# A change to a kernel

A Trainium2 kernel in raw Bass. Each change is traced through the code before it is run; then its result is given, and at the end why.

## The inputs

From the reference program:

~~~python
kernel_name = 'mk_hybrid_d1_jaxref_r8_9882a5'
~~~

The reference program's inputs, by name, type and shape:

~~~text
L0_attn_a_x: float32 [2, 1024, 512]
L0_attn_a_Wq: float32 [512, 512]
L0_attn_a_bq: float32 [512]
L0_attn_a_Wk: float32 [512, 512]
L0_attn_a_bk: float32 [512]
L0_attn_a_Wv: float32 [512, 512]
L0_attn_a_bv: float32 [512]
L0_attn_a_Wo: float32 [512, 512]
L0_attn_a_bo: float32 [512]
L0_attn_b_w_gate: float32 [1376, 512]
L0_attn_b_w_up: float32 [1376, 512]
L0_attn_b_w_down: float32 [512, 1376]
L0_ffn_gate_w: int32 [512, 1792]
L0_ffn_gate_z: int32 [4, 1792]
L0_ffn_gate_s: float32 [4, 1792]
L0_ffn_up_w: int32 [512, 1792]
L0_ffn_up_z: int32 [4, 1792]
L0_ffn_up_s: float32 [4, 1792]
L0_ffn_down_w: int32 [1792, 512]
L0_ffn_down_z: int32 [14, 512]
L0_ffn_down_s: float32 [14, 512]
~~~

## The kernel

This version passes the check below. Parts that the changes do not touch are left out, as marked.

~~~python
import concourse.bass as bass
from concourse import mybir
from contextlib import ExitStack
from dataclasses import dataclass, field
F32 = mybir.dt.float32
F16 = mybir.dt.float16
BF16 = mybir.dt.bfloat16
I32 = mybir.dt.int32
ALU = mybir.AluOpType
ACT = mybir.ActivationFunctionType
AX = mybir.AxisListType
P = 128
B, L, D = 2, 1024, 512
NTOK = B * L
H, HD = 32, 16
KB = D // P
I_FFN = 1792
JB = I_FFN // P
I_TK = 1376
TKC = 4
TKW = I_TK // TKC
TKB = -(-I_TK // P)
KZERO = int(0.5 * I_TK)
EPS = 1e-5
XS = 2.0 ** 11
WS = 2.0 ** 10
QS = 4.0
OS = 2.0 ** 6
HS = 2.0 ** 4
ONES = QS * QS
MASKED = -1.0e30
SCALE = 0.25 / (QS * QS)
def wait(eng, sem, value):
    if isinstance(value, int) and value <= 0:
        return
    eng.wait_ge(sem, value)
def hold_regs(eng, name):
    return [eng.alloc_register(f"{name}_wait{i}") for i in range(3)]
def wait_held(eng, regs, *pairs):
    held = []
    for reg, (sem, value) in zip(regs, pairs):
        if isinstance(value, int):
            held.append((sem, value))
        else:
            eng.reg_mov(reg, value)
            held.append((sem, eng.snap(reg)))
    for sem, value in held:
        wait(eng, sem, value)
def first_then_loop(eng, n, peeled=1):
    for i in range(min(peeled, n)):
        yield i
    if n > peeled:
        with eng.Fori(peeled, n) as i:
            yield i
def is_first(i):
    return isinstance(i, int) and i == 0
def build(nc, x, WqT, bq, WkT, bk, WvT, bv, WoT, bo, wgT, wuT, wdT,
          gate_w, gate_z, gate_s, up_w, up_z, up_s, down_w, down_z, down_s, out):
    dram = lambda name, shape, dt: nc.dram_tensor(name, shape, dt, kind="Internal").ap()
# ... lines 60 to 66 left out
    with ExitStack() as keep:
        sbk = lambda n, s, d: keep.enter_context(nc.sbuf_tensor(n, s, d))
# ... lines 69 to 77 left out
def phase_project(nc, x, WqT, bq, WkT, bk, WvT, bv,
                  gate_w, gate_z, gate_s, up_w, up_z, up_s, ident, w_gate, w_up, q_scr, k_scr, v_scr):
    NCH, TPC = 4, 4
    CW = NTOK // NCH
    SPC = 2 * KB + TPC
    QK_SLOTS = 2 * KB
    with ExitStack() as ctx:
        sb = lambda n, s, d: ctx.enter_context(nc.sbuf_tensor(n, s, d))
        pb = lambda n, s, d: ctx.enter_context(nc.psum_tensor(n, s, d))
        sem = lambda n: ctx.enter_context(nc.semaphore(n))
# ... lines 88 to 94 left out
        stats = sb("stats", [P, TPC, 6], F32)
# ... lines 96 to 102 left out
        PW = I_FFN // 2
# ... lines 104 to 145 left out
        NPIECE = len(pieces)
        SLOTS = NCH * SPC
# ... lines 148 to 150 left out
        RSTD_AT, XN_AT = 2, 4
        block = ctx.enter_context(nc.Block())
        def load_x(queue, c):
            wait(queue, xn_ok, TPC * (c - 1))
            queue.dma_start(xin[:, c % 2, :, :], x[c * CW:(c + 1) * CW, :].rearrange("(t p) d -> p t d", p=P)
                            ).then_inc(x_in[c % 2], 16)
        @block.sync
        def _(sp):
            def load_piece(n):
                i = n % 3
                wsrc, zsrc, ssrc, view, _dst = pieces[n]
                wait(sp, dq_lo, n - 2)
                sp.dma_start(view(dq_w, i), wsrc).then_inc(dq_in[i], 16)
                sp.dma_start(view(dq_z, i), zsrc).then_inc(dq_in[i], 16)
                sp.dma_start(view(dq_s, i), ssrc).then_inc(dq_in[i], 16)
# ... lines 166 to 186 left out
            def rstd_chunk(c):
                pool.wait_ge(mv_ok, TPC * (c + 1))
                nc.gpsimd.tensor_scalar(rstd[:, :], mv[:, :, 1], EPS, XS ** -2, ALU.add, ALU.mult).then_inc(ve_ok, 1)
                pool.wait_ge(ve_ok, c + 1)
                nc.gpsimd.tensor_tensor(rstd[:, :], rstd[:, :], neghalf[:, 0:1].broadcast_to([P, TPC]), ALU.pow
                                        ).then_inc(rs_ok, 1)
# ... lines 193 to 203 left out
        def _(act):
            def xt_hi(c, t):
                act.wait_ge(tr_ok, TPC * c + t + 1)
                if t == 0:
                    wait(act, mm_ok, SPC * (c - 1))
                nc.scalar.activation(xT[c % 2][:, 0, :, t * P:(t + 1) * P], ptr[t % 2][:, :, :], ACT.Copy
                                     ).then_inc(xh_ok, 1)
            def weight_hi(m):
                act.wait_ge(w_in[m], 16)
                nc.scalar.activation(wqkv[:, m, 0, :, :], w_raw[:, m % 2, :, :], ACT.Copy, scale=WS).then_inc(w_hi, 1)
            def store_qk(n):
                c, u = n // QK_SLOTS, n % QK_SLOTS
                act.wait_ge(qkl_ok, n + 1)
                act.dma_start((q_scr, k_scr)[u // KB][(u % KB) * P:(u % KB + 1) * P, :, c * CW:(c + 1) * CW], qk_h[:, u % 2, :, :]).then_inc(qk_st[u % 2], 16)
            def store_v(n):
                act.wait_ge(vf_ok, n + 1)
                act.dma_start(v_scr[n * P:(n + 1) * P, :], v_f[:, n % 2, :]).then_inc(v_st[n % 2], 16)
# ... lines 221 to 255 left out
        def _(dve):
            def tile_stats(c, t):
                if t == 0:
                    if c:
                        dve.wait_ge(x_in[c % 2], 16 * ((c + 1) // 2))
                    wait(dve, xn_ok, TPC * c)
                if c == 0:
                    dve.wait_ge(x0_in[t], 16)
                nc.vector.bn_stats(stats[:, t, :], xin[:, c % 2, t, :]).then_inc(st_ok, 1)
            def moments(c):
                for t in range(TPC):
                    dve.wait_ge(st_ok, TPC * c + t + 1)
                    if t == 0:
                        wait(dve, rs_ok, c)
                    nc.vector.bn_aggr(mv[:, t, :], stats[:, t, :]).then_inc(mv_ok, 1)
            def normalise(c, t):
                dve.wait_ge(rs_ok, c + 1)
                wait(dve, tr_ok, TPC * c + t - 1)
                nc.vector.tensor_scalar(xn[:, t % 2, :], xin[:, c % 2, t, :], mv[:, t, 0:1], rstd[:, t:t + 1],
                                        ALU.subtract, ALU.mult).then_inc(xn_ok, 1)
            def xt_lo(c, t):
                dve.wait_ge(xh_ok, TPC * c + t + 1)
                nc.vector.tensor_tensor(xT[c % 2][:, 1, :, t * P:(t + 1) * P], ptr[t % 2][:, :, :],
                                        xT[c % 2][:, 0, :, t * P:(t + 1) * P], ALU.subtract).then_inc(xl_ok, 1)
            def weight_lo(m):
                dve.wait_ge(w_hi, m + 1)
                nc.vector.scalar_tensor_tensor(out=wqkv[:, m, 1, :, :], in0=w_raw[:, m % 2, :, :], scalar=WS,
                                               in1=wqkv[:, m, 0, :, :], op0=ALU.mult, op1=ALU.subtract).then_inc(w_lo, 1)
            def piece_mul(n):
                view = pieces[n][3]
                dve.wait_ge(dq_sub, n + 1)
                nc.vector.scalar_tensor_tensor(out=view(dq_s, n % 3), in0=view(dq_w, n % 3), scalar=WS,
                                               in1=view(dq_s, n % 3), op0=ALU.mult, op1=ALU.mult).then_inc(dq_mul, 1)
            def piece_lo(n):
                view, dst = pieces[n][3], pieces[n][4]
                dve.wait_ge(dq_hi, n + 1)
                nc.vector.tensor_tensor(dst[1], view(dq_s, n % 3), dst[0], ALU.subtract).then_inc(dq_lo, 1)
# ... lines 293 to 302 left out
            dve.wait_ge(b_in, 48)
            nc.vector.tensor_scalar(bias_qk[:, :, :], bias_raw[:, :, :], QS, None, ALU.mult).then_inc(b_ok, 1)
            weight_lo(1)
            weight_lo(2)
# ... lines 307 to 339 left out
            def transposes(c, t):
                pe.wait_ge(xn_ok, TPC * c + t + 1)
                wait(pe, xl_ok, TPC * c + t - 1)
                for k in range(KB):
                    tr = nc.tensor.transpose(ptr[t % 2][:, k, :], xn[:, t % 2, k * P:(k + 1) * P], ident[:, :])
                tr.then_inc(tr_ok, 1)
# ... lines 346 to 370 left out
def phase_attend(nc, ident, q_scr, k_scr, v_scr, o_scr, down_w, down_z, down_s, w_down, wgT, wuT, wdT, wgu_scr, wd_scr):
    QH = 4
    NQ = B * H // QH
    GPB = H // QH
    QR = QH * HD
    NB = L // P
    KR = 4 * HD
    BANK = 512
# ... lines 379 to 392 left out
    HALF = NB // 2
    assert N1 % 2 == 0 and N2 % 2 == 0
    with ExitStack() as ctx:
        sb = lambda n, s, d: ctx.enter_context(nc.sbuf_tensor(n, s, d))
        pb = lambda n, s, d: ctx.enter_context(nc.psum_tensor(n, s, d))
        sem = lambda n: ctx.enter_context(nc.semaphore(n))
        Q = [sb(f"Q{i}", [KR + 1, QH, L], F16) for i in range(2)]
        K = [sb(f"K{i}", [KR + 1, QH, L], F16) for i in range(2)]
        V = [sb(f"V{i}", [P, NB, QR], F32) for i in range(2)]
# ... lines 402 to 419 left out
        JH, DW = JB // 2, D // 4
# ... lines 421 to 461 left out
        NTK = len(tk_pieces)
        block = ctx.enter_context(nc.Block())
        QK_DMAS = 16 * 7
        order = attend_order(units1, units2, NB, QH, BANK)
# ... lines 466 to 485 left out
            def load_v(n, h, i):
                b, g = n // GPB, n % GPB
                wait_held(sp, regs, (va_ok, n - 1))
                v = v_scr[bass.ds(b * L, L), bass.ds(g * QR, QR)].rearrange("(n p) d -> p n d", p=P)
                sp.dma_start(V[i][:, :, :], v).then_inc(v_in[i], 16)
            def maxima_row(n, i):
                wait_held(sp, regs, (r1_ok, (N1 + 1) * (n + 1)))
                sp.dma_start(Q[i][KR:KR + 1, :, :].rearrange("o j t -> o (j t)"), mxT[:, :]).then_inc(m_in[i], 16)
            def store(n, h, i):
                b, g = n // GPB, n % GPB
                wait_held(sp, regs, (no_ok, n + 1))
                o = o_scr[bass.ds(b * L, L), bass.ds(g * QR, QR)].rearrange("(n p) d -> p n d", p=P)
                sp.dma_start(o, o_st[i][:, :, :].rearrange("p (n j) d -> p n (j d)", n=NB)).then_inc(o_out[i], 16)
# ... lines 499 to 503 left out
            def slot(n, h, i):
                load_qk(n + 2, h + 1, i, 0)
                maxima_row(n + 1, 1 - i)
                load_qk(n + 2, h + 1, i, 1)
                load_v(n + 2, h + 1, i)
                store(n, h, i)
# ... lines 510 to 520 left out
        def _(pool):
# ... lines 522 to 537 left out
            def beside_ones(n, h, i):
                wait_held(pool, regs, (v_in[i], 16 * (h + 1)), (av_ok, NB * (n - 1)))
                nc.gpsimd.tensor_tensor(Va[i][:, :, :, 0:HD], V[i][:, :, :].rearrange("p n (j d) -> p n j d", j=QH),
                                        Va[i][:, :, :, HD:2 * HD], ALU.mult).then_inc(va_ok, 1)
            def load_weights(m):
                rows, width, src, _stores = tk_pieces[m]
                wait(pool, tk_lo, m - 1)
                pool.dma_start(tk_raw[0:rows, m % 2, 0:width], src).then_inc(tk_in[m % 2], 16)
            def split_weights(m):
# ... lines 547 to 550 left out
                wait(pool, tk_st[m % 2], 32 * (m // 2))
                nc.gpsimd.tensor_scalar(raw, raw, WS, None, ALU.mult).then_inc(tk_up, 1)
                pool.wait_ge(tk_up, m + 1)
                nc.gpsimd.tensor_copy(hi, raw).then_inc(tk_hi, 1)
# ... lines 555 to 561 left out
            def load_down(m):
                j0, d0 = down_pieces[m]
                rows, cols = slice(j0, j0 + JH), slice(d0, d0 + DW)
                wait(pool, dq_step, 5 * m)
                pool.dma_start(dq_w[:, :, :], down_w[j0 * P:(j0 + JH) * P, cols].rearrange("(j p) d -> p j d", p=P)
                               ).then_inc(dq_in, 16)
                pool.dma_start(dq_z[:, :, :], down_z[rows, cols].unsqueeze(0).broadcast_to([P, JH, DW])
                               ).then_inc(dq_in, 16)
                pool.dma_start(dq_s[:, :, :], down_s[rows, cols].unsqueeze(0).broadcast_to([P, JH, DW])
                               ).then_inc(dq_in, 16)
            def split_down(m):
# ... lines 573 to 576 left out
                pool.wait_ge(dq_step, 5 * m + 1)
                nc.gpsimd.tensor_scalar(dq_t[:, :, :], dq_w[:, :, :], WS, None, ALU.mult).then_inc(dq_step, 1)
                pool.wait_ge(dq_step, 5 * m + 2)
                nc.gpsimd.tensor_tensor(dq_t[:, :, :], dq_t[:, :, :], dq_s[:, :, :], ALU.mult).then_inc(dq_step, 1)
# ... lines 581 to 598 left out
        def _(pe):
# ... lines 600 to 616 left out
            def maxima_transpose(n):
                pe.wait_ge(mx_ok, n + 1)
                nc.tensor.transpose(s1[0][0:QH * NB, 0:P], mx[:, :, :].rearrange("p j n -> p (j n)"), ident[:, :]
                                    ).then_inc(s1_ok, 1)
# ... lines 621 to 649 left out
            def output_transpose(n):
                pe.wait_ge(oc_ok, n + 1)
                for qb in range(NB):
                    tr = nc.tensor.transpose(po[:, qb * P:(qb + 1) * P], oT[:, qb * P:(qb + 1) * P], ident[:, :])
                tr.then_inc(ot_ok, 1)
            def slot(n, h, i, first=False, last=False):
                hn = h + 1 if i else h
                for kind, a, b in order:
# ... lines 658 to 681 left out
        def _(act):
            nc.scalar.preload_act_table(ACT.Exp)
            def copy_out(n):
                act.wait_ge(av_ok, NB * (n + 1))
                act.wait_ge(ot_ok, n)
                nc.scalar.activation(oT[:, :], po[:, :], ACT.Copy).then_inc(oc_ok, 1)
            def exp(n, u):
                j0, j1, kb = units2[u]
                if j0 == 0:
                    wait(act, av_ok, NB * n + kb - 1)
                act.wait_ge(s2_ok, N2 * n + u + 1)
                w = L - kb * P
                scores = s2[u % 2][:, :].rearrange("p (j q) -> p j q", j=j1 - j0)[:, :, 0:w]
                nc.scalar.activation(pr[:, kb % 2, j0:j1, 0:w], scores, ACT.Exp, scale=SCALE).then_inc(e2_ok, 1)
            def slot(n, first=False):
                for kind, a, b in order:
                    if kind == "shifted":
                        exp(n, a)
                    elif kind == "products before" and not first:
                        copy_out(n - 1)
# ... lines 702 to 706 left out
        def _(dve):
            def maxima(n, h, i, u):
                j0, j1, qb, k0, w = units1[u]
                dve.wait_ge(s1_ok, (N1 + 1) * n + u + 1)
                dst = mx[:, j0:j1, qb] if k0 == 0 else mx2[:, j0:j1, qb - HALF]
                nc.vector.tensor_reduce(dst, s1[u % 2][:, 0:(j1 - j0) * w].rearrange("p (j k) -> p j k", k=w),
                                        AX.X, ALU.max).then_inc(r1_ok, 1)
            def maxima_end(n, h, i):
                dve.wait_ge(r1_ok, (N1 + 1) * n + N1)
                nc.vector.tensor_tensor(mx[:, :, HALF:NB], mx[:, :, HALF:NB], mx2[:, :, :], ALU.max).then_inc(mx_ok, 1)
                dve.wait_ge(s1_ok, (N1 + 1) * (n + 1))
                hp, ip = (h, 0) if i else (h - 1, 1)
                wait(dve, m_in[1 - i], 16 * (h if i == 0 else h + 1))
                nc.vector.tensor_scalar(mxT[:, :], s1[0][0:QH * NB, 0:P], -1.0 / ONES, None, ALU.mult).then_inc(r1_ok, 1)
            def divide(n, h, i):
                dve.wait_ge(ot_ok, n + 1)
                dve.wait_ge(no_ok, n)
                o = po[:, :].rearrange("p (g c) -> p g c", c=2 * HD)
                nc.vector.reciprocal(rec[:, :], o[:, :, HD]).then_inc(rc_ok, 1)
                dve.wait_ge(rc_ok, n + 1)
                dve.wait_ge(o_out[i], 16 * h)
                nc.vector.tensor_tensor(o_st[i][:, :, :], o[:, :, 0:HD],
                                        rec[:, :].unsqueeze(2).broadcast_to([P, NB * QH, HD]), ALU.mult
                                        ).then_inc(no_ok, 1)
            for u in range(N1):
                maxima(0, 0, 0, u)
            maxima_end(0, 0, 0)
            def slot(n, h, i, first=False):
                hn = h + 1 if i else h
                for kind, a, b in order:
                    if kind == "maxima":
                        maxima(n + 1, hn, 1 - i, a)
                    elif kind == "output before" and not first:
                        divide(n - 1, h if i else h - 1, 1 - i)
                    elif kind == "maxima end":
                        maxima_end(n + 1, hn, 1 - i)
# ... lines 743 to 748 left out
def attend_order(units1, units2, NB, QH, BANK):
    HOP = 80
    LEAD = 300
    NS = 3
    L = NB * P
# ... lines 754 to 756 left out
    for _slot in range(NS):
        order = []
# ... lines 759 to 822 left out
def phase_output(nc, x, WoT, bo, ident, o_scr, x1_scr):
    NT = NTOK // P
    with ExitStack() as ctx:
        sb = lambda n, s, d: ctx.enter_context(nc.sbuf_tensor(n, s, d))
        pb = lambda n, s, d: ctx.enter_context(nc.psum_tensor(n, s, d))
        sem = lambda n: ctx.enter_context(nc.semaphore(n))
# ... lines 829 to 833 left out
        X = sb("cX", [P, NT, D], F32)
# ... lines 835 to 851 left out
        def _(sp):
            regs = hold_regs(sp, "sp_c")
            for t in first_then_loop(sp, NT // 2):
                for i in range(2):
                    wait_held(sp, regs, (tr_ok, 2 * t + i - 1))
                    sp.dma_start(o_in[:, i, :], o_scr[bass.ds((2 * t + i) * P, P), :]).then_inc(o_ld[i], 16)
        @block.gpsimd
        def _(pool):
            def load_x(n):
                wait(pool, tr_ok, 2 * (n - 2) + 1)
                pool.dma_start(X[:, 2 * n:2 * n + 2, :], x[2 * n * P:(2 * n + 2) * P, :].rearrange("(t p) d -> p t d", p=P)
                               ).then_inc(x_ld[n % 2], 16)
# ... lines 864 to 874 left out
            def transposes(t, h, i):
                pe.wait_ge(o_ld[i], 16 * (h + 1))
                wait(pe, lo_ok, t - 1)
                for k in range(KB):
                    tr = nc.tensor.transpose(ptr[i][:, k, :], o_in[:, i, k * P:(k + 1) * P], ident[:, :])
                tr.then_inc(tr_ok, 1)
            def product(t, i):
                pe.wait_ge(lo_ok, t + 1)
                wait(pe, x_ok, t - 1)
                ops = [(a, k, b) for k in range(KB) for a, b in ((0, 0), (0, 1), (1, 0))]
                for n, (a, k, b) in enumerate(ops):
                    if isinstance(t, int) and t == 0 and n % 3 == 0:
                        pe.wait_ge(w_lo, k + 1)
                    mm = nc.tensor.matmul(pmm[i][:, :], oT[:, i, a, k, :], w[:, b, k, :], start=(n == 0),
                                          stop=(n == len(ops) - 1))
                mm.then_inc(mm_ok, 1)
# ... lines 891 to 900 left out
        def _(act):
# ... lines 902 to 904 left out
            def store(t):
                act.wait_ge(x_ok, t + 1)
                act.dma_start(x1_scr[t * P:(t + 1) * P, :], X[:, t, :]).then_inc(x1_st, 16)
            for t in range(NT):
                act.wait_ge(tr_ok, t + 1)
                wait(act, mm_ok, t - 1)
                nc.scalar.activation(oT[:, t % 2, 0, :, :], ptr[t % 2][:, :, :], ACT.Copy, scale=OS).then_inc(hi_ok, 1)
                if t == 0:
                    for k in range(KB):
                        act.wait_ge(w_ld[k], 16)
                        nc.scalar.activation(w[:, 0, k, :], w_raw[:, k, :], ACT.Copy, scale=WS).then_inc(w_hi, 1)
                if t >= 2:
                    store(t - 2)
# ... lines 918 to 922 left out
            def lo(t, i):
                dve.wait_ge(hi_ok, t + 1)
                nc.vector.scalar_tensor_tensor(out=oT[:, i, 1, :, :], in0=ptr[i][:, :, :], scalar=OS,
                                               in1=oT[:, i, 0, :, :], op0=ALU.mult, op1=ALU.subtract).then_inc(lo_ok, 1)
            def add(t, i):
                dve.wait_ge(mm_ok, t + 1)
                dve.wait_ge(xb_ok, t + 1)
                xt = X[:, bass.ds(t, 1), :] if not isinstance(t, int) else X[:, t:t + 1, :]
                xt = xt.rearrange("p o d -> p (o d)")
                nc.vector.scalar_tensor_tensor(out=xt, in0=pmm[i][:, :], scalar=1.0 / (OS * WS), in1=xt,
                                               op0=ALU.mult, op1=ALU.add).then_inc(x_ok, 1)
# ... lines 934 to 946 left out
def phase_mlp(nc, ident, w_gate, w_up, w_down, wgu_scr, wd_scr, x1_scr, out):
    TPC = 2
    NC = NTOK // P // TPC
    CW = TPC * P
    NBITS = N_BITS
    UNSCALE = 1.0 / (XS * WS)
    GU = TKC * TPC
    DB = 3
    DG = -(-TKB // DB)
    DU = TPC * DG
    RING = 4
    XR = 5
    NDT = 3
    assert 2 * KZERO == I_TK
    ROWS_LAST = I_TK - (TKB - 1) * P
    GF = max(CW, TKW)
    with ExitStack() as ctx:
        sb = lambda n, s, d: ctx.enter_context(nc.sbuf_tensor(n, s, d))
        pb = lambda n, s, d: ctx.enter_context(nc.psum_tensor(n, s, d))
        sem = lambda n: ctx.enter_context(nc.semaphore(n))
        X = sb("X", [P, XR, TPC, D], F32)
        ring = sb("ring", [P, RING, DB * 2 * D], F16)
        ax = [sb(f"ax{i}", [P, TPC, I_TK], F32) for i in range(2)]
# ... lines 970 to 977 left out
        kept = [sb(f"kept{i}", [P, I_TK], F16) for i in range(TPC)]
        T = sb("T", [P, TPC], I32)
        TF = T[:, :].bitcast(F32)
# ... lines 981 to 995 left out
        def tile_of(c, t):
            return X[:, c % XR, t, :]
        class Norm:
# ... lines 999 to 1012 left out
            def on_pool(self, pool, n):
                pool.wait_ge(self.var_ok, n + 1)
                nc.gpsimd.tensor_tensor(self.rstd[:, :], self.rstd[:, :], neghalf[:, 0:1].broadcast_to([P, TPC]),
                                        ALU.pow).then_inc(self.rstd_ok, 1)
            def statistics(self, dve, n, c):
                wait(dve, self.xn_ok, TPC * n)
                nc.vector.memset(self.carrier[:, 0:1], 0.0)
                for t in range(TPC):
                    nc.vector.bn_stats(self.stats[:, t, :], tile_of(c, t)).then_inc(self.stats_ok, 1)
                dve.wait_ge(self.stats_ok, TPC * (n + 1))
                nc.vector.memset(self.carrier[:, 1:2], 0.0)
                for t in range(TPC):
                    nc.vector.bn_aggr(self.mv[:, t, :], self.stats[:, t, :]).then_inc(self.mv_ok, 1)
                dve.wait_ge(self.mv_ok, TPC * (n + 1))
                nc.vector.tensor_scalar(self.rstd[:, :], self.mv[:, :, 1], EPS, XS ** -2, ALU.add, ALU.mult
                                        ).then_inc(self.var_ok, 1)
            def normalise(self, dve, n, c):
                dve.wait_ge(self.rstd_ok, n + 1)
                for t in range(TPC):
                    nc.vector.tensor_scalar(xn[:, t, :], tile_of(c, t), self.mv[:, t, 0:1], self.rstd[:, t:t + 1],
                                            ALU.subtract, ALU.mult).then_inc(self.xn_ok, 1)
            def low_parts(self, dve, n):
                for t in range(TPC):
                    dve.wait_ge(self.hi_ok, TPC * n + t + 1)
                    nc.vector.tensor_tensor(self.xT[:, 1, :, t * P:(t + 1) * P], tr[t][:, :, :],
                                            self.xT[:, 0, :, t * P:(t + 1) * P], ALU.subtract).then_inc(self.lo_ok, 1)
            def on_tensor(self, pe, n):
                for t in range(TPC):
                    pe.wait_ge(self.xn_ok, TPC * n + t + 1)
                    for k in range(KB):
                        m = nc.tensor.transpose(tr[t][:, k, :], xn[:, t, k * P:(k + 1) * P], ident[:, :])
                    m.then_inc(self.tr_ok, 1)
            def on_scalar(self, act, n):
                for t in range(TPC):
                    act.wait_ge(self.tr_ok, TPC * n + t + 1)
                    nc.scalar.activation(self.xT[:, 0, :, t * P:(t + 1) * P], tr[t][:, :, :], ACT.Copy
                                         ).then_inc(self.hi_ok, 1)
# ... lines 1050 to 1071 left out
        hm_ok = sem("hm_ok")
# ... lines 1073 to 1077 left out
        stages = mlp_stages(NC, GU, DU)
        def ring_count(s, gates, downs):
            return 32 * gates + (32 if s == RING - 1 else 16) * downs
        block = ctx.enter_context(nc.Block())
        @block.sync
        def _(sp):
            def load_x(c):
                if c >= XR:
                    sp.wait_ge(o_st, 16 * (c - XR + 1))
                sp.dma_start(X[:, c % XR, :, :], x1_scr[c * CW:(c + 1) * CW, :].rearrange("(t p) d -> p t d", p=P)
                             ).then_inc(x_in[c % XR], 16)
# ... lines 1089 to 1104 left out
            def load_d(k):
                for d in range(DG):
                    if k + 1 < NC:
                        wait(sp, gm_ok, GU * (k + 1) + TPC * (3 + d // 2))
                    else:
                        wait(sp, dm_ok, DU * (k - 1) + DG + d + 1)
                    full = min(DB, TKB - 1 - DB * d)
                    sp.dma_start(ring[:, d, 0:full * 2 * D].rearrange("p (j w) -> p j w", j=full),
                                 wd_scr[DB * d:DB * d + full].rearrange("j p a d -> p j (a d)")).then_inc(ring_in[d], 16)
                    if full < DB:
                        sp.dma_start(ring[0:ROWS_LAST, d, full * 2 * D:(full + 1) * 2 * D],
                                     wd_scr[TKB - 1, 0:ROWS_LAST].rearrange("p a d -> p (a d)")).then_inc(ring_in[d], 16)
            def store(s):
                sp.wait_ge(xa_ok, TPC * (s.user + 1))
                sp.dma_start(out[s.c * CW:(s.c + 1) * CW, :].rearrange("(t p) d -> p t d", p=P),
                             X[:, s.c % XR, :, :]).then_inc(o_st, 16)
# ... lines 1121 to 1131 left out
            for s in over:
                store(s)
            sp.wait_ge(o_st, 16 * NC)
        @block.gpsimd
        def _(pool):
            nc.gpsimd.memset(neghalf[:, :], -0.5).then_inc(half_ok, 1)
            pool.wait_ge(half_ok, 1)
            def low(f, j):
                pool.wait_ge(hh_ok, JB * f + j + 1)
                nc.gpsimd.tensor_tensor(hT[j % 2][:, 1, :], h[j % 2][:, :], hT[j % 2][:, 0, :], ALU.subtract
                                        ).then_inc(hl_ok, 1)
            def mask(k, t):
                pool.wait_ge(f_ok, FIN * k + FIN_KEPT[t])
                nc.gpsimd.tensor_tensor(pp[k % 2][:, t, :], pp[k % 2][:, t, :], kept[t][:, :], ALU.mult
                                        ).then_inc(hm_ok, 1)
            norms["f1"].on_pool(pool, 0)
            for b in range(NBITS):
# ... lines 1149 to 1164 left out
        def _(pe):
# ... lines 1166 to 1178 left out
            def product(s, j):
                pe.wait_ge(hl_ok, JB * s.f + j + 1)
                for t in range(TPC):
                    if j == 0:
                        wait(pe, xa_ok, TPC * (s.user - 1) + t + 1)
                    for a, b in ((0, 0), (0, 1), (1, 0)):
                        m = nc.tensor.matmul(acc[t][:, :], hT[j % 2][:, a, t * P:(t + 1) * P], w_down[:, b, j, :],
                                             start=(j == 0 and a == 0 and b == 0), stop=(j == JB - 1 and a == 1))
                m.then_inc(dn_ok, 1)
            def gate_unit(s, v):
# ... lines 1189 to 1194 left out
                for m in range(2):
# ... lines 1196 to 1199 left out
                    ops = [(a, kb, b) for kb in range(KB) for a, b in ((0, 0), (0, 1), (1, 0))]
                    for n, (a, kb, b) in enumerate(ops):
                        mm = nc.tensor.matmul((ga, ub)[m][v % 2][:, 0:TKW], norms["g"].xT[:, a, kb, t * P:(t + 1) * P],
                                              wr[:, b, kb, :], start=(n == 0), stop=(n == len(ops) - 1))
                mm.then_inc(gm_ok, 1)
            def turn(s, v):
                k, t, d = s.c, v // DG, v % DG
                if d == 0:
                    pe.wait_ge(hm_ok, TPC * k + t + 1)
                wait(pe, dl_ok, DU * k + v - 1)
                for n, j in enumerate(range(DB * d, min(DB * (d + 1), TKB))):
                    w = min(P, I_TK - j * P)
                    m = nc.tensor.transpose(tr[v % 2][0:w, n, :], pp[k % 2][:, t, j * P:j * P + w], ident[:, :])
                m.then_inc(dt_ok, 1)
            def product_tk(s, v):
# ... lines 1215 to 1217 left out
                if t == 0:
                    pe.wait_ge(ring_in[d], ring_count(d, s.gates_done, k + 1))
                for n, j in enumerate(range(DB * d, min(DB * (d + 1), TKB))):
                    w = min(P, I_TK - j * P)
                    wr = ring[0:w, d, n * 2 * D:(n + 1) * 2 * D].rearrange("p (a d) -> p a d", a=2)
                    for a, b in ((0, 0), (0, 1), (1, 0)):
                        m = nc.tensor.matmul(acc[t][:, :], dT[v % NDT][0:w, a, n, :], wr[:, b, :],
                                             start=(j == 0 and a == 0 and b == 0), stop=(j == TKB - 1 and a == 1))
                m.then_inc(dm_ok, 1)
            norms["f1"].on_tensor(pe, 0)
            left = None
            for s in stages:
                if s.kind == "down":
                    for name, use in s.before:
                        pe.wait_ge(norms[name].lo_ok, TPC * (use + 1))
                    turn(s, 0)
                    turn(s, 1)
                    if left:
                        product(left, JB - 2)
                        product(left, JB - 1)
                        left = None
                for n, slot in enumerate(s.slots):
                    for name, use, _c in slot.turns:
                        norms[name].on_tensor(pe, use)
                    if s.kind in ("f1", "f2"):
                        block_of(s, n)
                        if n >= 2:
                            product(s, n - 2)
                    elif s.kind == "gates":
                        gate_unit(s, n)
                    else:
                        pe.wait_ge(dl_ok, DU * s.c + n + 1)
                        if n + 2 < DU:
                            turn(s, n + 2)
                        product_tk(s, n)
                    if left and n < 2:
                        product(left, JB - 2 + n)
                left = s if s.kind in ("f1", "f2") else None
                if left and s.alone:
                    product(left, JB - 2)
                    product(left, JB - 1)
                    left = None
                for name, use, _c in s.after:
                    norms[name].on_tensor(pe, use)
        @block.scalar
        def _(act):
            nc.scalar.preload_act_table(ACT.Silu)
            def signs(k, i):
                if i:
                    act.wait_ge(u_ok, NBITS * k + i)
                else:
                    act.wait_ge(t0_ok, k + 1)
                    wait(act, hm_ok, TPC * k)
                wait(act, p_ok, NBITS * k + i)
                nc.scalar.activation(kept[1][:, :], ax[k % 2][:, 1, :], ACT.Sign, scale=-1.0, bias=TF[:, 1:2],
                                     accum_out=cnt[:, 1:2]).then_inc(c1_ok, 1)
            def silu(s, j):
                act.wait_ge(gu_ok, JB * s.f + j + 1)
                wait(act, h_ok, JB * s.f + j - 1)
                nc.scalar.activation(g[j % 2][:, 0:CW], ga[j % 2][:, 0:CW], ACT.Silu, scale=UNSCALE).then_inc(si_ok, 1)
            def high(s, j):
                act.wait_ge(h_ok, JB * s.f + j + 1)
                wait(act, dn_ok, JB * s.f + j - 1)
                nc.scalar.activation(hT[j % 2][:, 0, :], h[j % 2][:, :], ACT.Copy).then_inc(hh_ok, 1)
            def gate_parts(s, v):
                k, c, t = s.c, v // TPC, v % TPC
                if v == 0:
                    wait(act, f_ok, FIN * (k - 1))
                act.wait_ge(gm_ok, GU * k + v + 1)
                wait(act, gp_ok, GU * k + v - 1)
                wait(act, ab_ok, GU * k + v - 1)
                nc.scalar.activation(g[v % 2][:, 0:TKW], ga[v % 2][:, 0:TKW], ACT.Silu, scale=UNSCALE).then_inc(gs_ok, 1)
                act.wait_ge(gs_ok, GU * k + v + 1)
                nc.scalar.activation(ax[k % 2][:, t, c * TKW:(c + 1) * TKW], g[v % 2][:, 0:TKW], ACT.Abs
                                     ).then_inc(ab_ok, 1)
            def turned(s, v):
                act.wait_ge(dt_ok, DU * s.c + v + 1)
                if v == 0:
                    act.wait_ge(dn_ok, JB * s.ffns_done)
                wait(act, dm_ok, DU * s.c + v - NDT + 1)
                for rows, n0, n1_ in split_rows(v % DG):
                    m = nc.scalar.activation(dT[v % NDT][0:rows, 0, n0:n1_, :], tr[v % 2][0:rows, n0:n1_, :], ACT.Copy)
                    m.then_inc(dh_ok, 1)
            norms["f1"].on_scalar(act, 0)
            for s in stages:
                for n, slot in enumerate(s.slots):
                    for name, use, _c in slot.turns:
                        norms[name].on_scalar(act, use)
                    bits = [(k, item) for k, item in slot.items if item < NBITS]
                    if s.kind in ("f1", "f2"):
                        silu(s, n)
                        for k, i in bits[:1]:
                            signs(k, i)
                        high(s, n)
                        bits = bits[1:]
                    elif s.kind == "gates":
                        gate_parts(s, n)
                    else:
                        turned(s, n)
                    for k, i in bits:
                        signs(k, i)
                if s.kind == "gates":
                    act.wait_ge(ab_ok, GU * (s.c + 1))
                for name, use, _c in s.after:
                    norms[name].on_scalar(act, use)
        @block.vector
        def _(dve):
            def first_trials(k):
                dve.wait_ge(ab_ok, GU * (k + 1))
                wait(dve, f_ok, FIN * k)
                nc.vector.memset(TF[:, :], 2.0).then_inc(t0_ok, 1)
            def search(k, i):
                n = NBITS * k + i
                wait(dve, u_ok, n)
                if i == 0:
                    dve.wait_ge(t0_ok, k + 1)
                nc.vector.tensor_scalar(junk[:, :], ax[k % 2][:, 0, :], TF[:, 0:1], -float(KZERO), ALU.is_lt, ALU.add,
                                        accum_out=cnt[:, 0:1]).then_inc(c0_ok, 1)
                dve.wait_ge(c0_ok, n + 1)
                dve.wait_ge(c1_ok, n + 1)
                nc.vector.tensor_scalar(pat[:, :], cnt[:, :], 0.0, pow2[:, i:i + 1], ALU.is_ge, ALU.mult).then_inc(p_ok, 1)
                dve.wait_ge(p_ok, n + 1)
                nc.vector.scalar_tensor_tensor(out=T[:, :], in0=pat[:, :], scalar=nextb[:, i:i + 1], in1=T[:, :],
                                               op0=ALU.bitwise_xor, op1=ALU.bitwise_xor).then_inc(u_ok, 1)
            def finish(k, n):
                t1 = TF[:, 1:2]
                wait(dve, f_ok, FIN * k + n)
                if n == 0:
                    dve.wait_ge(u_ok, NBITS * (k + 1))
                t, m = (0, n) if n < FIN_KEPT[0] else (1, n - FIN_KEPT[0])
                if t == 0 and m == 0:
                    op = nc.vector.tensor_copy(thr[:, 0:1], TF[:, 0:1])
                elif t == 1 and m == 0:
                    op = nc.vector.scalar_tensor_tensor(out=succ[:, :], in0=t1, scalar=2.0 ** -24 * (1 + 2.0 ** -10),
# ... lines 1352 to 1354 left out
                elif t == 1 and m == 2:
                    op = nc.vector.tensor_scalar(junk[:, :], ax[k % 2][:, 1, :], succ[:, :], 0.0, ALU.is_lt, ALU.add,
                                                 accum_out=below[:, :])
                elif t == 1 and m == 3:
                    op = nc.vector.tensor_scalar(below[:, :], below[:, :], float(KZERO), None, ALU.is_lt)
                elif t == 1 and m == 4:
                    op = nc.vector.scalar_tensor_tensor(out=thr[:, 1:2], in0=step[:, :], scalar=below[:, :], in1=t1,
                                                        op0=ALU.mult, op1=ALU.add)
                else:
                    m -= 1 if t == 0 else 5
                    a, th, kp = ax[k % 2][:, t, :], thr[:, t:t + 1], kept[t][:, :]
                    if m == 0:
                        op = nc.vector.tensor_scalar(junk[:, :], a, th, 0.0, ALU.is_lt, ALU.add,
# ... lines 1368 to 1371 left out
                    elif m == 2:
                        op = nc.vector.tensor_scalar(junk[:, :], a, th, None, ALU.is_equal)
                    elif m == 3:
                        if k:
                            dve.wait_ge(hm_ok, TPC * (k - 1) + t + 1)
                        op = nc.vector.tensor_tensor_scan(kp, junk[:, :], junk[:, :], 0.0, ALU.add, ALU.max)
                    elif m == 4:
                        op = nc.vector.scalar_tensor_tensor(out=kp, in0=kp, scalar=nties[:, t:t + 1], in1=junk[:, :],
# ... lines 1380 to 1384 left out
            def inner(s, j):
                dve.wait_ge(si_ok, JB * s.f + j + 1)
                wait(dve, hl_ok, JB * s.f + j - 1)
                nc.vector.scalar_tensor_tensor(out=h[j % 2][:, :], in0=ub[j % 2][:, 0:CW], scalar=HS * UNSCALE,
                                               in1=g[j % 2][:, 0:CW], op0=ALU.mult, op1=ALU.mult).then_inc(h_ok, 1)
            def gate_product(s, v):
                k, c, t = s.c, v // TPC, v % TPC
                if v == 0:
                    wait(dve, dt_ok, DU * (k - 1))
                dve.wait_ge(gs_ok, GU * k + v + 1)
                nc.vector.scalar_tensor_tensor(out=pp[k % 2][:, t, c * TKW:(c + 1) * TKW], in0=ub[v % 2][:, 0:TKW],
                                               scalar=HS * UNSCALE, in1=g[v % 2][:, 0:TKW], op0=ALU.mult,
                                               op1=ALU.mult).then_inc(gp_ok, 1)
            def turned_low(s, v):
                dve.wait_ge(dh_ok, (DU + 2) * s.c + v + 1 + (v // DG) + (v % DG == DG - 1))
                for rows, n0, n1_ in split_rows(v % DG):
                    m = nc.vector.tensor_tensor(dT[v % NDT][0:rows, 1, n0:n1_, :], tr[v % 2][0:rows, n0:n1_, :],
                                                dT[v % NDT][0:rows, 0, n0:n1_, :], ALU.subtract)
                m.then_inc(dl_ok, 1)
            def take_in(s, t):
                if s.kind == "down":
                    dve.wait_ge(dm_ok, DU * s.c + DG * (t + 1))
                else:
                    dve.wait_ge(dn_ok, JB * (s.f + 1))
                nc.vector.scalar_tensor_tensor(out=tile_of(s.c, t), in0=acc[t][:, :], scalar=1.0 / (HS * WS),
                                               in1=tile_of(s.c, t), op0=ALU.mult, op1=ALU.add).then_inc(xa_ok, 1)
            def statistics(name, use, c, after):
                if after is not None:
                    dve.wait_ge(xa_ok, TPC * (after.user + 1))
                else:
                    dve.wait_ge(x_in[c % XR], 16 * (c // XR + 1))
                norms[name].statistics(dve, use, c)
            statistics("f1", 0, 0, None)
            norms["f1"].normalise(dve, 0, 0)
            norms["f1"].low_parts(dve, 0)
            dve.wait_ge(cst, 2 * NBITS)
            for s in stages:
                for n, slot in enumerate(s.slots):
                    if s.kind in ("f1", "f2"):
                        inner(s, n)
                    elif s.kind == "gates":
                        gate_product(s, n)
                    else:
                        turned_low(s, n)
                    for done, t in slot.taken:
                        take_in(done, t)
                    for name, use, c in slot.stats:
                        statistics(name, use, c, s.source(name, c))
                    for name, use, c in slot.scaled:
                        norms[name].normalise(dve, use, c)
                    for name, use, _c in slot.lows:
                        norms[name].low_parts(dve, use)
                    for k, item in slot.items:
                        if item == 0:
                            first_trials(k)
                        if item < NBITS:
                            search(k, item)
                        else:
                            finish(k, item - NBITS)
                for done, t in s.taken_after:
                    take_in(done, t)
                for name, use, c in s.after:
                    statistics(name, use, c, s.source(name, c))
                    norms[name].normalise(dve, use, c)
                    norms[name].low_parts(dve, use)
N_CHUNKS = NTOK // P // 2
FIN = 18
FIN_KEPT = (7, 18)
N_BITS = 31
def split_rows(d):
    blocks = min(3, TKB - 3 * d)
    if 3 * d + blocks == TKB:
        return [(P, 0, blocks - 1), (I_TK - (TKB - 1) * P, blocks - 1, blocks)]
    return [(P, 0, blocks)]
@dataclass
class Slot:
    taken: list = field(default_factory=list)
    stats: list = field(default_factory=list)
    scaled: list = field(default_factory=list)
    turns: list = field(default_factory=list)
    lows: list = field(default_factory=list)
    items: list = field(default_factory=list)
@dataclass
class Stage:
    kind: str
    c: int
    slots: list
    f: int = 0
    user: int = 0
    gates_done: int = 0
    downs_done: int = 0
    ffns_done: int = 0
    norm: str = ""
    use: int = 0
    alone: bool = False
    before: list = field(default_factory=list)
    after: list = field(default_factory=list)
    taken_after: list = field(default_factory=list)
    sources: dict = field(default_factory=dict)
    def source(self, name, c):
        return self.sources.get((name, c))
def mlp_order(NC):
    order = [("f1", 0), ("gates", 0), ("f1", 1), ("f1", 2), ("gates", 1), ("down", 0)]
    for k in range(1, NC - 3):
        order += [("f1", k + 2), ("f2", k - 1), ("gates", k + 1), ("down", k)]
    order += [("f1", NC - 1), ("gates", NC - 2), ("down", NC - 3)]
    order += [("f2", NC - 4), ("gates", NC - 1), ("down", NC - 2)]
    return order + [("f2", NC - 3), ("f2", NC - 2), ("down", NC - 1), ("f2", NC - 1)]
def mlp_stages(NC, GU, DU):
    lengths = {"f1": JB, "f2": JB, "gates": GU, "down": DU}
    stages = [Stage(kind, c, [Slot() for _ in range(lengths[kind])]) for kind, c in mlp_order(NC)]
    at = {(s.kind, s.c): n for n, s in enumerate(stages)}
    f = user = gates = downs = 0
    for s in stages:
        s.f, s.user, s.gates_done, s.downs_done, s.ffns_done = f, user, gates, downs, f
        f += s.kind in ("f1", "f2")
        user += s.kind != "gates"
        gates += s.kind == "gates"
        downs += s.kind == "down"
    uses = {"f1": 0, "g": 0, "f2": 0}
    for p, s in enumerate(stages):
        if s.kind == "down":
            continue
        source = {"f1": None, "gates": ("f1", s.c), "f2": ("down", s.c)}[s.kind]
        host = p - 1 if p and stages[p - 1].kind != "down" else p - 2
        apart = source is not None and at[source] == p - 1
        if s.kind == "gates":
            s.norm = "g"
        else:
            s.norm = "f1" if s.kind == "f1" else "f2"
            if host >= 0 and not apart and stages[host].norm == s.norm:
                s.norm = "f2" if s.norm == "f1" else "f1"
        s.use = uses[s.norm]
        uses[s.norm] += 1
        if p == 0:
            continue
        where = stages[p - 1 if apart else host]
        where.sources[s.norm, s.c] = None if source is None else stages[at[source]]
        entry = (s.norm, s.use, s.c)
        if apart:
            where.after, where.alone = [entry], True
        else:
            a, b, e = (1, 2, 5) if where.kind != "gates" else (2, 3, 5)
            where.slots[a].stats = [entry]
            where.slots[b].scaled = [entry]
            where.slots[e].turns = [entry]
            where.slots[e].lows = [entry]
    hosted = ("f1", 0)
    for s in stages:
        if s.kind == "down":
            s.before = [hosted]
        for name, use, _c in [entry for slot in s.slots for entry in slot.lows] + s.after:
            hosted = (name, use)
    for s, after in zip(stages, stages[1:] + [None]):
        if s.kind == "down":
            s.slots[DU - 2].taken.append((s, 0))
            if s.after:
                s.taken_after = [(s, 1)]
            else:
                after.slots[0].taken.append((s, 1))
        elif s.kind != "gates":
            if after is None or s.alone:
                s.alone = True
                s.taken_after = [(s, 0), (s, 1)]
            else:
                after.slots[0 if after.kind == "down" else 1].taken += [(s, 0), (s, 1)]
    spans = {"f1": 3860, "f2": 3860, "gates": 3460, "down": 1800}
    evictions = {"f1": 430, "f2": 430, "gates": 530, "down": 460}
    costs = [2450] * N_BITS + [80, 1740, 150, 950, 3180, 1650, 1900, 250, 250, 1740, 150, 150, 1740, 150, 950, 3180,
                               1650, 1900]
    for k in range(NC):
        first = at["gates", k] + 1
        own = [(slot, spans[s.kind], evictions[s.kind] + 700 * len(slot.taken) + 1800 * len(slot.stats)
                + 1100 * len(slot.scaled) + 1400 * len(slot.lows))
               for s in stages[first:at["down", k]] for slot in s.slots][:-2]
        length = sum(span for _slot, span, _duty in own)
        work = sum(duty for _slot, _span, duty in own) + sum(costs)
        item = passed = done = 0
        for slot, span, duty in own:
            passed += span
            done += duty
            while item < len(costs) and (done + costs[item] // 2) * length <= passed * work:
                slot.items.append((k, item))
                done += costs[item]
                item += 1
        own[-1][0].items += [(k, n) for n in range(item, len(costs))]
    return stages
def kernel(**inputs):
    import numpy as np
    import concourse.bacc as bacc
    from concourse.bass_utils import run_bass_kernel_spmd
    nc = bacc.Bacc("TRN2", target_bir_lowering=False, num_devices=1)
    a = {k.replace("L0_", ""): np.asarray(v) for k, v in inputs.items()}
    arrays = {"x": a["attn_a_x"].reshape(NTOK, D)}
    for n in "qkvo":
        arrays[f"W{n}T"] = a[f"attn_a_W{n}"].T
        arrays[f"b{n}"] = a[f"attn_a_b{n}"]
    for n in "qk":
        arrays[f"b{n}"] = arrays[f"b{n}"].reshape(KB, P).T
    arrays["wgT"] = a["attn_b_w_gate"].T
    arrays["wuT"] = a["attn_b_w_up"].T
    arrays["wdT"] = a["attn_b_w_down"].T
    for n in ("gate", "up", "down"):
        for f in "wzs":
            arrays[f"{n}_{f}"] = a[f"ffn_{n}_{f}"]
    arrays = {k: np.ascontiguousarray(v) for k, v in arrays.items()}
    aps = {k: nc.dram_tensor(f"in_{k}", v.shape, mybir.dt.from_np(v.dtype), kind="ExternalInput").ap()
           for k, v in arrays.items()}
    out = nc.dram_tensor("out", (NTOK, D), F32, kind="ExternalOutput").ap()
    build(nc, out=out, **aps)
    r = run_bass_kernel_spmd(nc, [{f"in_{k}": v for k, v in arrays.items()}], core_ids=[0])
    return r.results[0]["out"].reshape(B, L, D)
~~~

## The check

Each version is built for the chip and then run in the instruction-level simulator with its race detector on. The run must end, and the outputs must be finite and agree with the reference within bounds. A version can fail by a data race, a semaphore race, a deadlock, NaN or inf, wrong values, a read of memory that it has not written, or a refusal by the build. The simulator fills memory that was never written with NaN and refuses most reads of bytes that still belong to an earlier tile. The race detector takes semaphore waits and drains, with what follows from them, as order. Queue order serves between TensorE's matmuls and transposes, except in the row-tile case below; on another engine it does not order a compute instruction's write after an earlier compute instruction's read, whatever the distance. It also counts as data races, when nothing orders them, two engines on one PSUM bank and 32-partition quadrant, reads included; two matmuls from different row tiles of one tiling mode into one bank and quadrant; and two Pool instructions in which different Q7 cores both read or both write the same 16 partitions, the cores being counted from each operand's start partition. A wait on an engine's compute instruction covers its earlier compute instructions. Most reads of SBUF or PSUM bytes last written under another tensor's name are refused, padding included.

## Change 1, to the kernel above

~~~diff
--- before.py
+++ after.py
@@ -1483,13 +1483,23 @@
     sources: dict = field(default_factory=dict)
     def source(self, name, c):
         return self.sources.get((name, c))
+FFN_ALONE = (3, 6)
 def mlp_order(NC):
-    order = [("f1", 0), ("gates", 0), ("f1", 1), ("f1", 2), ("gates", 1), ("down", 0)]
-    for k in range(1, NC - 3):
-        order += [("f1", k + 2), ("f2", k - 1), ("gates", k + 1), ("down", k)]
-    order += [("f1", NC - 1), ("gates", NC - 2), ("down", NC - 3)]
-    order += [("f2", NC - 4), ("gates", NC - 1), ("down", NC - 2)]
-    return order + [("f2", NC - 3), ("f2", NC - 2), ("down", NC - 1), ("f2", NC - 1)]
+    ffns = [("f1", 1), ("f1", 2)]
+    for k in range(NC - 3):
+        ffns += [("f1", k + 3), ("f2", k)]
+    ffns += [("f2", NC - 3), ("f2", NC - 2)]
+    order = [("f1", 0), ("gates", 0)]
+    for k in range(NC):
+        first, second = ffns[0], ffns[1] if k not in FFN_ALONE else None
+        ffns = ffns[1 if second is None else 2:]
+        order.append(first)
+        if k + 1 < NC:
+            order.append(("gates", k + 1))
+        if second:
+            order.append(second)
+        order.append(("down", k))
+    return order + [("f2", NC - 1)]
 def mlp_stages(NC, GU, DU):
     lengths = {"f1": JB, "f2": JB, "gates": GU, "down": DU}
     stages = [Stage(kind, c, [Slot() for _ in range(lengths[kind])]) for kind, c in mlp_order(NC)]
@@ -1552,22 +1562,28 @@
     evictions = {"f1": 430, "f2": 430, "gates": 530, "down": 460}
     costs = [2450] * N_BITS + [80, 1740, 150, 950, 3180, 1650, 1900, 250, 250, 1740, 150, 150, 1740, 150, 950, 3180,
                                1650, 1900]
-    for k in range(NC):
-        first = at["gates", k] + 1
-        own = [(slot, spans[s.kind], evictions[s.kind] + 700 * len(slot.taken) + 1800 * len(slot.stats)
-                + 1100 * len(slot.scaled) + 1400 * len(slot.lows))
-               for s in stages[first:at["down", k]] for slot in s.slots][:-2]
-        length = sum(span for _slot, span, _duty in own)
-        work = sum(duty for _slot, _span, duty in own) + sum(costs)
-        item = passed = done = 0
-        for slot, span, duty in own:
-            passed += span
-            done += duty
-            while item < len(costs) and (done + costs[item] // 2) * length <= passed * work:
-                slot.items.append((k, item))
-                done += costs[item]
-                item += 1
-        own[-1][0].items += [(k, n) for n in range(item, len(costs))]
+    own = [(s, n, spans[s.kind], evictions[s.kind] + 700 * len(slot.taken) + 1800 * len(slot.stats)
+            + 1100 * len(slot.scaled) + 1400 * len(slot.lows))
+           for s in stages[at["gates", 0] + 1:at["down", NC - 1]] for n, slot in enumerate(s.slots)]
+    length = sum(span for _s, _n, span, _duty in own)
+    work = sum(duty for _s, _n, _span, duty in own) + NC * sum(costs)
+    items = [(k, n) for k in range(NC) for n in range(len(costs))]
+    passed = done = 0
+    for s, n, span, duty in own:
+        passed += span
+        done += duty
+        here = stages.index(s)
+        after = stages[here + 1]
+        while items:
+            k, item = items[0]
+            if here <= at["gates", k]:
+                break
+            due = after == stages[at["down", k]] and n >= len(s.slots) - 3
+            if not due and (done + costs[item] // 2) * length > passed * work * 1.04:
+                break
+            s.slots[n].items.append(items.pop(0))
+            done += costs[item]
+    assert not items
     return stages
 def kernel(**inputs):
     import numpy as np
~~~

### Trace

1. The hunks in order.
 - `FFN_ALONE` and `mlp_order`: the order of stages alters, and with it `f`, `user`, norm names, hosts, `before`, `taken`, `after`.
 - The pacing block of `mlp_stages`: one global schedule replaces one per chunk. It alters which slot carries each `(k, item)`, and so the order of `signs`, `search`, `finish` and `mask`. These touch `kept`, `T`, `cnt`, `ax`, `thr` and `t0_ok`, `c1_ok`, `u_ok`, `f_ok`, `hm_ok`.
 - No buffer declaration or shape changes.

2. The order by hand. NC = 2048/128/2 = 8, JB = 14, GU = 8, DU = 8. `ffns` has 2+10+2 = 14 entries, and the loop takes 6·2+2 = 14. The result, as prefix f1 0, g0, then per k:
 - f1 1, g1, f1 2, d0
 - f1 3, g2, f2 0, d1
 - f1 4, g3, f2 1, d2
 - f1 5, g4, d3
 - f2 2, g5, f1 6, d4
 - f2 3, g6, f1 7, d5
 - f2 4, g7, d6
 - f2 5, f2 6, d7
 - f2 7

 Each g c follows f1 c, and each f2 c follows d c.

3. Does the weight ring lose count? Gates and downs keep their mutual order g0, g1, d0, g2, d1 … g7, d6, d7, so their `gates_done` and `ring_count` keep their values. `load_d(k)` waits on `gm_ok` of gates k+1, which still precede down k. `load_g` and the sync loop are left out.

4. The X ring of five. f1 7 needs slot 2, so f2 2 must be stored. f2 2 stands in group k=4, and the statistics of f1 7 are hosted in g6, a group later. f1 5 is hosted in f2 1, and needs f2 0, which is taken in d1. The data order suffices; the queue order of `load_x` and `store` is left out.

5. Norms. g1 now directly follows f1 1, so it is `apart`: f1 1 becomes `alone` with `after=[("g",1,1)]`, the shape g0 already had behind f1 0. f1 3 is hosted by f1 2 (norm f1) and flips to f2. f2 6 is hosted by f2 5 and flips to f1. No host reads the `xT` being refilled. The `tr` banks before a down are guarded by `pe.wait_ge(norms[name].lo_ok, TPC * (use + 1))`.

6. `xa_ok` order. f stages are taken in the next gates' slot 1 or the next down's slot 0, a down's t=0 in its slot 6, and t=1 in the next stage's slot 0. For f1 3, g2, f2 0, d1 the takes come in `user` order. f followed by down: the PE issues `turn` 0 and 1, then the left products, before any `dl_ok` wait, so `act.wait_ge(dn_ok, JB * s.ffns_done)` can be met.

7. Buffers when chunk k+1 starts early. `gate_parts` waits `f_ok` FIN·(k-1) before rewriting `ax[k % 2]`. `gate_product` waits `dt_ok` DU·(k-1) for `pp`. `signs(k, 0)` waits `hm_ok` TPC·k before writing `kept[1]`. `first_trials` waits `f_ok` FIN·k. No race shows, but the third wait is new company for a slot: can the end of chunk k-1 and item 0 of chunk k share one slot? Before, chunk k's items started only after gates k, while chunk k-1's ended two slots before those gates did.

8. The pacing numbers.
 - `length` = 14·54040 + 7·27680 + 7·14400 = 1,051,120.
 - Evictions: 84,280 + 29,680 + 25,760 = 139,720.
 - Takes: 24 from f stages (f1 1 is alone, f2 6 lands in d7) plus 14 from downs, 38·700 = 26,600.
 - Hosted norms: 19·4300 = 81,700.
 - `sum(costs)` = 75,950 + 21,760 = 97,710, times 8 = 781,680.
 - `work` = 1,029,700, times 1.04 = 1,070,888. An item is placed while done + cost/2 ≤ 1.01881·passed.

9. f1 2 by hand. Before it, passed = 54,040 + 27,680 = 81,720, and duty = 6,020 (f1 1) + 8,540 (g1 hosting f1 2) = 14,560.
 - Slot 8: passed = 116,460, target 118,650, duty 14,560 + 3,870 + 4,300 = 22,730, leaving 95,920 for items. Item 47 needs 94,160 + 825 = 94,985 and goes in; item 48 needs 96,760 and does not.
 - Slot 9: passed = 120,320, target 122,583, duty 23,160, leaving 99,423. Item (0,48) needs 96,760 and goes in. Item (1,0) needs 97,710 + 1,225 = 98,935 and goes in too, because g1 is already past.

 So slot 9 of f1 2 carries (0,48) and (1,0).

10. The engines in that slot. Act runs `silu(s, 9)`, then `for k, i in bits[:1]: signs(k, i)`, then `high(s, 9)`. `signs(1, 0)` waits `wait(act, hm_ok, TPC * k)`, that is 2, so `mask(0, 1)` must finish. That mask waits `f_ok` ≥ 18, met only by `finish(0, 17)`, item (0,48), in this same slot on Vector. Vector reaches it: `inner(9)` needs `si_ok` and low 7.

 Pool also owes `low(s.f, 9)`, which waits `hh_ok`, incremented by `high(s, 9)`, behind `signs(1, 0)` on Act. If Pool takes `low` before `mask` in a slot, the ring closes: low 9 waits for high 9, high 9 for signs(1,0), signs for mask(0,1), and mask sits behind low 9. The Trainium skill gives Act and Pool in-order queues, so neither can step past its wait.

 The Pool loop that fixes this order is left out. With mask before low, the slot would run through.

11. Other chunk borders, with the same sum (about 3,500 per f slot).
 - Chunk 1 ends at 195,420. In f2 0 slot 3, about 195,730 is available: it ends there, and (2,0), needing 196,645, falls to slot 4. Not shared.
 - Chunk 2 ends in g3, chunk 3 in f1 5, chunk 4 in g5, chunk 5 in f2 3, chunk 6 in f2 4. In each, the next chunk's gates are not yet past, so `here <= at["gates", k]` breaks.

 Only f1 2 slot 9 is mixed.

12. Gates straight into f (g2 into f2 0): `silu` writes `g[0]`, last read by `gate_product` 6. Its order goes through `gu_ok` and `block_of`, left out; the old g0 to f1 1 passed the same lines. `stages.index(s)` and `==` separate stages by `kind` and `c`.

13. Weighing. Buffers, ring, norms and counts close. One fault candidate stands: a first sign test that waits for a mask of its own slot, placed before the `high` that Pool's `low` needs. On Vector each slot starts with the stage's own work and items come later; with that habit on Pool too, the cycle is certain on every schedule. The margin (488 in the pacing sum) and the unseen Pool order leave room for a pass, but a hang in the third FFN block is the likelier forecast.

Verdict before the run: it deadlocks (chance of passing: 41 in 100).

### Result

The version deadlocked.

~~~text
DeadlockException: Deadlock detected!
simulate(): machine quiescent with 54 timeline(s) still parked — deadlock:
  core 0 I-16234: parked on SemWait { wait: SyncWait { sync_type: semaphore, id: 244, ant_name: Some("hm_ok"), wait_mode: sem_ge_imm, wait_value: Some(2), wait_reg: None }, receive_overhead_ns: 4 }
  core 0 I-19117: parked on SemWait { wait: SyncWait { sync_type: semaphore, id: 240, ant_name: Some("c1_ok"), wait_mode: sem_ge_imm, wait_value: Some(32), wait_reg: None }, receive_overhead_ns: 7 }
  core 0 I-4951: parked on SemWait { wait: SyncWait { sync_type: semaphore, id: 248, ant_name: Some("dm_ok"), wait_mode: sem_ge_imm, wait_value: Some(5), wait_reg: None }, receive_overhead_ns: 0 }
  core 0 I-5287: parked on SemWait { wait: SyncWait { sync_type: semaphore, id: 226, ant_name: Some("hh_ok"), wait_mode: sem_ge_imm, wait_value: Some(38), wait_reg: None }, receive_overhead_ns: 35 }
[cut]
~~~

## Trying a fix

Step 10 found this fault. `hm_ok` 2 is Act's `signs(1, 0)`; `c1_ok` 32 is Vector's `search(1, 0)`; `hh_ok` 38 = 14·2 + 9 + 1 is Pool's `low(2, 9)`. The printed message is cut. The pacing loop must keep a chunk's item 0 out of the slot that ends its predecessor.

~~~diff
--- before.py
+++ after.py
@@ -1577,5 +1577,5 @@
         while items:
             k, item = items[0]
-            if here <= at["gates", k]:
+            if here <= at["gates", k] or (item == 0 and s.slots[n].items):
                 break
             due = after == stages[at["down", k]] and n >= len(s.slots) - 3
~~~

Item (1,0) moves to slot 10 of f1 2, so `high(s, 9)` no longer stands behind it; `low` 9 and `mask(0, 1)` can finish first. Slot 10 then carries three items, since (1,2) needs 126,475 of about 126,518, and `bits[1:]` puts the later two after `high`. The item order and the due slots remain. The left-out Pool and sync loops may still hide a lag or a wrong load order in the new stage sequence, so some risk stays. Chance of passing: 73 in 100.

The patched version passed the check.

The run confirms that the patched version passes the check; it was not run on a chip. The patch cures the fault and gives up only the sharing of one slot. The forecast's "Slot 10 then carries three items" is false: 23,590 + 97,710 + 4,900 + 1,225 = 127,425 for (1,2) exceeds about 126,515, so only (1,1) follows `high`. Another place to mend is Act, with `signs(k, 0)` after `high`.

## Why change 1 failed

Rule, from the code and the strict-FIFO queues that the Trainium skill's PSUM and TensorE pages give: a queue parked on a semaphore cannot reach later instructions, so a cycle of waits never ends.

Before the change the per-chunk pacing protected these Act lines: a chunk's items ended two slots before the end of the next gates, and the next chunk's items began after those gates.

A chip would hang too: it has the same semaphores and FIFO queues, and the Trainium skill's page on debugging hangs names unsatisfiable waits.

The trace in hindsight. The trace's forecast was right. Steps 9 and 10 decided it; recounted, 118,650, 22,730, 95,920, 122,583, 99,423 and the margin 488 all hold, and so does step 11's claim that no other slot is mixed.

Step 6 is false in "before any `dl_ok` wait": `turn` itself runs `wait(pe, dl_ok, DU * k + v - 1)`. For k = 0 the values are -1 and 0 and are skipped, but for k = 1 they are 7 and 8. They are already met, since the previous down's last slot waited for 8, so the step's conclusion stands. Its list of takes also misses f2 5: the next stage is f2 6, so `after.slots[0 if after.kind == "down" else 1]` puts them in slot 1 of f2 6, still in `user` order. It misses too the takes in `taken_after`: both of f1 0, f1 1 and f2 7, and t=1 of d7, which has no place in the next stage's slot 0; these also keep `user` order.

Step 10 left the Pool order open, because that loop is left out; the first run's message settled it. The patched version's pass fits a Pool loop that issues a slot's mask before the next slot's `low`.

To carry over. When a schedule change puts work into new company, as where the last item of one chunk and the first of the next share a slot, follow that stretch on every in-order engine and check that no wait depends on an increment that the waiting queue itself still holds back.
